# A change to a kernel

A Trainium2 kernel in raw Bass. Each change is traced through the code before it is run; then its result is given, and at the end why.

## The inputs

The reference program's inputs, by name, type and shape:

~~~text
x: float32 [8, 128, 256]
ctx_2048: float32 [8, 128, 256]
mask_1x1x2048x2048_if1: int32 [1, 1, 256, 256]
L0_attn_Wq: float32 [2048, 256]
L0_attn_bq: float32 [2048]
L0_attn_Wk: float32 [512, 256]
L0_attn_bk: float32 [512]
L0_attn_Wv: float32 [512, 256]
L0_attn_bv: float32 [512]
L0_attn_Wo: float32 [256, 2048]
L0_attn_bo: float32 [256]
L0_attn_key_weights: float32 [32]
L0_xattn_wq: float32 [128, 128]
L0_xattn_bq: float32 [128]
L0_xattn_wk: float32 [128, 128]
L0_xattn_bk: float32 [128]
L0_xattn_wv: float32 [128, 128]
L0_xattn_bv: float32 [128]
L0_xattn_wo: float32 [128, 128]
L0_xattn_bo: float32 [128]
L0_ffn_W_up: float32 [1024, 256]
L0_ffn_W_gate: float32 [1024, 256]
L0_ffn_W_down: float32 [256, 1024]
~~~

## The kernel

This version passes the check below. Parts that the changes do not touch are left out, as marked.

~~~python
from contextlib import ExitStack
import numpy as np
import concourse.bass as bass
from concourse import mybir
F32 = mybir.dt.float32
F16 = mybir.dt.float16
BF16 = mybir.dt.bfloat16
I32 = mybir.dt.int32
ALU = mybir.AluOpType
ACT = mybir.ActivationFunctionType
AX = mybir.AxisListType
B, S, D = 8, 128, 256
P = 128
KD = D // P
NH, NKV, HD = 32, 8, 64
GRP = NH // NKV
NPAIR = NKV // 2
XH, XC, XG = 16, 8, 4
XJ = XH // XG
T = D
TB = T // P
E = 1024
ET = E // P
NF = ET // 2
BIG = 1.0e30
MROW, MSCALE = 24, 256.0
HS = 1.0 / 32
EPS_LN, EPS_Q = 1e-5, 1e-8
HUGE = 2.0 ** 100
# ... lines 30 to 38 left out
NQKV = (NH + 2 * NKV) * HD
R_K, R_V, R_Q = 0, NKV * HD, 2 * NKV * HD
R_BO, R_XBV, R_KW = NQKV, NQKV + D, NQKV + D + P
WROW = NQKV + D + P + NH
SELF_SIGNALS = dict(
    ln1=3, rstd1=1, xn1=1, xres=1, xnT_ps=1, xnT=1,
    qkv_ps=6, rope_mul=10, biased=5, roped=5, hi=5, lo=5, kswap=1, v_sb=1,
    qkT_ps=6, qkT=6, s_ps=8, masked=32, expd=32, rsum=8, normed=8, pT_ps=8, pT=8, pv=8, oT=4, o_ps=1, x1=1)
CROSS_SIGNALS = dict(
    ln2=3, rstd2=1, xn2=1, xproj=3, xr_mul=4, xr_sum=2, xr_hi=2, xr_lo=2, xv=1, sel_ps=4, kst=2, qst=2, kz=4,
    nat_ps=16, xmax=16, mt=1, mt_ps=1, mrow=1, qaug=1, st_ps=16, xexp=16, xpv=16, oraw=4, bc_ps=4, bc=4, onorm=4,
    wo_ps=1, x2=1)
FFN_SIGNALS = dict(
    ln3=3, rstd3=1, xn3=1, x3T_ps=1, x3h=1, x3l=1,
    ff_ps=NF, ftanh=NF, fact=NF, fhid=NF, fh=NF, fl=NF, dn_ps=1, outt=1)
def body():
    o = []
    def add(text):
        for word in text.split():
            chain, step = word.split(".")
            name = step.rstrip("0123456789")
            o.append((chain, name, int(step[len(name):] or 0)))
    add("S.ln_stats F.ln_stats C.ln_stats S.ln_apply F.ln_apply C.ln_apply S.transpose_x S.qkv0 C.proj_k F.transpose_x S.qkv1 C.proj_v")
    add("S.rope0 F.low_x S.v_out C.rope_k S.bias0 S.qkv2 F.up_gate0 C.v_out C.proj_q S.rope1 S.bias1 F.up_gate1 F.tanh0")
    add("S.qkv3 C.spread0 S.high0 F.act0 C.rope_q S.low0 F.high0 F.tanh1 S.rope2 S.bias2 S.qkv4 C.spread1 C.spread2 C.spread3")
    add("S.transpose0 S.transpose1 F.up_gate2 S.high1 F.act1 F.low0 C.zero_k S.low1 S.transpose2 F.tanh2 F.high1")
    add("S.rope3 S.bias3 F.up_gate3 S.qkv5 C.scores0 C.scores1 C.max0 F.act2 F.low1 C.max1 S.high2 S.low2 S.transpose3 F.tanh3 F.high2")
    add("C.scores2 C.scores3 S.rope4 S.bias4 F.act3 F.low2 F.high3 C.max2 C.max3 S.high3 S.low3 S.transpose4 F.low3 F.down0")
    add("C.scores4 C.scores5 C.scores6 C.max4 C.max5 F.out0 C.scores7 C.max6 S.high4 S.low4 S.transpose5")
    for h in range(7, XH):
        if h + 1 < XH:
            add(f"C.scores{h + 1}")
        add(f"C.max{h}")
        if h == 9:
            add("S.scores0 S.mask0 S.exp0")
    add("C.max_pack0 C.max_transpose0 C.add_max0")
    for k in range(1, NKV + 3):
        h = 2 * (k - 1)
        g = (h - 6) // XJ
        done = h % XJ == 2 and g >= 0
        p = k - 2
        add(f"S.transpose_p{p}" if 0 <= p < NKV else "")
        add(f"S.scores{k}" if k < NKV else "")
        add(f"C.transposed{h}" if h < XH else "")
        add(f"S.copy_p{p}" if 0 <= p < NKV else "")
        add(f"C.out{g}" if done else "")
        add(f"S.recip{k - 1}" if k - 1 < NKV else "")
        add(f"S.mask{k}" if k < NKV else "")
        add(f"C.exp{h}" if h < XH else "")
        add(f"C.pv{h - 2}" if 0 <= h - 2 < XH else "")
        add(f"C.sums{g}" if done else "")
        add(f"C.transposed{h + 1}" if h < XH else "")
        add(f"S.pv{p}" if 0 <= p < NKV else "")
        add(f"C.pv{h - 1}" if 0 <= h - 2 < XH else "")
        add(f"S.exp{k}" if k < NKV else "")
        add(f"C.exp{h + 1}" if h < XH else "")
        add(f"C.recip{g} C.scale{g}" if done else "")
        if 0 <= p < NKV and p % 2:
            add(f"S.o_out{p // 2}")
        if k >= NKV - 1:
            add(f"S.wo{k - NKV + 1}")
    add("C.wo0 C.x2_out0 S.x1_out0")
    return o
BODY = body()
def steps_of(chains):
    return [step for step in BODY if step[0] in chains]
def first_steps():
    o = []
    for step in steps_of("S"):
        o.append(step)
        for after, n in (((("S", "scores", 0)), 0), (("S", "scores", 2), 1), (("S", "scores", 3), 2), (("S", "scores", 4), 3), (("S", "scores", 5), 4)):
            if step == after:
                o.append(("W", "weights", n))
    return o
def build(nc, x, ctx, mask_n, mask_t, w_qkv, w_o, rows, cols, xw, xwo, w_up, w_gate, w_down, c32, c16, out):
    with ExitStack() as st:
        def sb(name, shape, dt=F32):
            return st.enter_context(nc.sbuf_tensor(name, shape, dt))
        def sem(name):
            return st.enter_context(nc.semaphore(name))
# ... lines 119 to 121 left out
        colb = sb("colb", [P, 5])
        wqkv = sb("wqkv", [P, KD, NQKV])
        wo = sb("wo", [P, NPAIR, GRP, D])
        xw_sb = sb("xw_sb", [P, 5, P])
        xwo_sb = sb("xwo_sb", [P, XG, P])
        ffw = sb("ffw", [P, 3, KD * E])
# ... lines 128 to 141 left out
        def c(name):
            return k32[:, C32[name][0]:C32[name][1]]
# ... lines 144 to 162 left out
        x1 = sb("x1", [P, D])
        ctx_sb = sb("ctx_sb", [P, D])
        xn2 = sb("xn2", [P, T])
        st2, mv2, rs2 = sb("st2", [P, 6]), sb("mv2", [P, 3]), sb("rs2", [P, 1])
# ... lines 167 to 173 left out
        qaug = sb("qaug", [P, XG, T], F16)
        kz = sb("kz", [P, XG, XJ, T], F16)
        vaug = sb("vaug", [P, TB, XH, 32])
        xnm = sb("xnm", [P, XG, XJ, TB])
        mt = sb("mt", [P, TB, XG, P], F16)
        xpT = ffw[:, 0, 0:1024].rearrange("p (n m t) -> p n m t", n=2, m=TB)
        oraw = ffw[:, 0, 1024:2048].rearrange("p (g t) -> p g t", g=XG)
        bcs = ffw[:, 2, 0:512].rearrange("p (n t) -> p n t", n=2)
        x2 = ffw[:, 2, 512:768]
        xn3 = ffw[:, 2, 768:1024]
        st3, mv3, rs3 = sb("st3", [P, 6]), sb("mv3", [P, 3]), sb("rs3", [P, 1])
        x3 = ffw[:, 2, 1024:1280].bitcast(F16).rearrange("p (v k s) -> p v k s", v=2, k=KD)
        hid = ffw[:, 1, 1024:2048].bitcast(F16).rearrange("p (v e s) -> p v e s", v=2, e=ET)
        outt = ffw[:, 2, 1280:1536]
        PS = st.enter_context(nc.psum_tensor("PS", [P, 8, 512], F32))
        A = [PS[:, n, :] for n in range(4)]
        Bk = [PS[:, n, :] for n in range(4, 8)]
        def scores_bank(h):
            return Bk[h % 2 if h < 6 else (h - 4) % 4]
        QB = (A[0], A[1], A[3])
        fe = ffw[:, 1, 0:1024].rearrange("p (f n) -> p f n", f=NF)
        sg = {n: sem(n) for n in (*SELF_SIGNALS, *CROSS_SIGNALS, *FFN_SIGNALS)}
        per = {**SELF_SIGNALS, **CROSS_SIGNALS, **FFN_SIGNALS}
# ... lines 197 to 199 left out
        tabs, rbs, zeroed, nbs, ffsum, totals, scales, terns, pool_set, flagged = (
            sem(n) for n in ("tabs", "rbs", "zeroed", "nbs", "ffsum", "totals", "scales", "terns", "pool_set", "flagged"))
        passed = sem("passed")
        def wait(eng, name, b, k):
            v = b * per[name] + k
            if not (type(v) is int and v <= 0):
                eng.wait_ge(sg[name], v)
        block = st.enter_context(nc.Block())
        def run(steps, order, **batch):
            for chain, name, n in order:
                if name in steps[chain]:
                    steps[chain][name](batch[chain], n)
        def rounds(eng, steps):
            run(steps, steps_of("SC"), S=1, C=0)
            with eng.Fori(2, B) as i:
                run(steps, BODY, S=i, C=i - 1, F=i - 2)
            run(steps, steps_of("CF"), C=B - 1, F=B - 2)
            run(steps, steps_of("F"), F=B - 1)
        @block.sync
        def _(sp):
            sp.sem_inc(out_free, 1)
            sp.dma_start(x_sb[:], x[0]).then_inc(x_in, 16)
            sp.dma_start(k32[:], c32).then_inc(d_const, 16)
            sp.dma_start(wqkv[:, :, 0:2 * NKV * HD], w_qkv[:, :, 0:2 * NKV * HD]).then_inc(d_wkv, 16)
            sp.dma_start(wqkv[:, :, 2 * NKV * HD:], w_qkv[:, :, 2 * NKV * HD:]).then_inc(d_wq, 16)
            sp.dma_start(wo[:], w_o).then_inc(d_wo, 16)
            sp.dma_start(ctx_sb[:], ctx[0]).then_inc(ctx_in, 16)
            sp.wait_ge(sg["xn1"], 1)
            sp.wait_ge(sg["xres"], 1)
            sp.dma_start(x_sb[:], x[1]).then_inc(x_in, 16)
            def load_x(b):
                sp.wait_ge(sg["xn1"], b)
                sp.wait_ge(sg["xres"], b)
                src = x[b] if type(b) is int else x[bass.ds(b, 1)].rearrange("a p n -> (a p) n")
                sp.dma_start(x_sb[:], src).then_inc(x_in, 16)
            def load_ctx(b):
                sp.wait_ge(sg["xproj"], (b - 1) * 3 + 2)
                src = ctx[b] if type(b) is int else ctx[bass.ds(b, 1)].rearrange("a p n -> (a p) n")
                sp.dma_start(ctx_sb[:], src).then_inc(ctx_in, 16)
            def store(b):
                sp.wait_ge(sg["outt"], b + 1)
                dst = out[b] if type(b) is int else out[bass.ds(b, 1)].rearrange("a p n -> (a p) n")
                sp.dma_start(dst, outt[:]).then_inc(out_st, 16)
                sp.wait_ge(out_st, b * 16 + 16)
                sp.sem_inc(out_free, 1)
            load_x(2)
            load_ctx(1)
            with sp.Fori(2, B - 1) as i:
                load_x(i + 1)
                load_ctx(i)
                store(i - 2)
            load_ctx(B - 1)
            for b in range(B - 3, B):
                store(b)
        @block.tensor
        def _(pe):
            mm = nc.tensor.matmul
            def weights(_, n):
                if n == 2:
                    pe.wait_ge(zeroed, 1)
                    pe.wait_ge(ffsum, 4)
                    mm(Bk[0][:, 0:4], ones[:], small[:, 0:4], start=True, stop=True).then_inc(totals, 1)
# ... lines 262 to 268 left out
            def s_qkv(b, n):
                if n == 0:
                    wait(pe, "xnT", b, 1)
                    wait(pe, "masked", b, 0)
                    wait(pe, "x1", b, 0)
                    pe.wait_ge(d_wkv, 16)
                elif n == 2:
# ... lines 276 to 309 left out
            def s_transpose_p(b, g):
                wait(pe, "normed", b, g + 1)
                wait(pe, "pT", b, g) if g else wait(pe, "qkT", b, 6)
                for j in range(GRP):
                    last = nc.tensor.transpose(A[2][:, j * P:(j + 1) * P], ex[:, g % 2, j, :], ident)
                last.then_inc(sg["pT_ps"], 1)
            def s_pv(b, g):
# ... lines 317 to 323 left out
                mm(A[3][HD * e:HD * e + HD, :], v_sb[:, g * HD:(g + 1) * HD], pT[:, g % 2, :],
                   start=True, stop=True).then_inc(sg["pv"], 1)
            def s_wo(b, n):
                if n == 0:
                    pe.wait_ge(d_wo, 16)
                    wait(pe, "masked", b, NH - GRP)
                wait(pe, "oT", b, n + 1)
                for j in range(GRP):
                    last = mm(A[0][:, 0:D], oT[:, n, j, :], wo[:, n, j, :], start=(n == 0 and j == 0), stop=(n == NPAIR - 1 and j == GRP - 1))
                if n == NPAIR - 1:
                    last.then_inc(sg["o_ps"], 1)
            def c_proj_k(b, _):
                pe.wait_ge(d_x, 32)
                pe.wait_ge(ctx_in, b * 16 + 16)
                wait(pe, "x2", b, 0)
                for m in range(2):
                    last = mm(Bk[0][:, m * T:(m + 1) * T], xw_sb[:, 2 + m, :], ctx_sb[:], start=True, stop=True)
                last.then_inc(sg["xproj"], 1)
            def c_proj_v(b, _):
                for m in range(TB):
                    last = mm(Bk[1][:, m * P:(m + 1) * P], ctx_sb[:, m * P:(m + 1) * P], xw_sb[:, 4, :], start=True, stop=True)
                last.then_inc(sg["xproj"], 1)
            def c_proj_q(b, _):
                wait(pe, "xn2", b, 1)
                wait(pe, "xv", b, 1)
                for m in range(2):
                    last = mm(Bk[1][:, m * T:(m + 1) * T], xw_sb[:, m, :], xn2[:], start=True, stop=True)
                last.then_inc(sg["xproj"], 1)
            def c_spread(b, n):
                wait(pe, "xr_lo", b, n // 2 + 1)
                if n == 1:
                    wait(pe, "xr_mul", b, 4)
                elif n >= 2:
                    wait(pe, "kst", b, n - 1)
                for q in range(2):
                    hg = 2 * (n % 2) + q
                    for v, name in enumerate((("k_hi", "k_lo"), ("q_hi", "q_lo"))[n // 2]):
                        at = C16[name][0] + hg * P
                        last = mm(Bk[n % 2][:, q * T:(q + 1) * T], k16[:, at:at + P], xhl[:, n // 2, v, :], start=(v == 0), stop=(v == 1))
                last.then_inc(sg["sel_ps"], 1)
            hidden = {}
            def masked(dst, pairs, stop):
                mm(dst, bigi[:, 0, :], pairs, start=False, stop=False)
                mm(dst, bigi[:, 1, :], pairs, start=False, stop=False)
                return mm(dst, k16[:, P:2 * P], pairs, start=False, stop=stop)
            def c_scores(b, h):
                if h == 0:
                    wait(pe, "kz", b, XJ)
                    wait(pe, "qst", b, 2)
                elif 2 <= h < 6:
                    wait(pe, "xmax", b, h - 1)
                elif h >= 8:
                    wait(pe, "xmax", b, h - 3)
                elif h == 6:
                    wait(pe, "outt", b, 0)
                def products(hide):
                    for m in range(TB):
                        dst = scores_bank(h)[:, m * T:(m + 1) * T]
                        last = mm(dst, qst[:, h // XJ, m * P:(m + 1) * P], kz[:, h // XJ, h % XJ, :], start=True, stop=not hide)
                        if hide:
                            last = masked(dst, nbn[:, m, :], True)
                    last.then_inc(sg["nat_ps"], 1)
                with pe.If(hidden["any"]):
                    products(True)
                with pe.Else():
                    products(False)
            def c_max_transpose(b, _):
                wait(pe, "mt", b, 1)
                dst = Bk[2].bitcast(F16)
                for hg in range(XG):
                    for m in range(TB):
                        last = nc.tensor.transpose(dst[:, hg * T + m * P:hg * T + (m + 1) * P], mt[:, m, hg, :], ident16)
                last.then_inc(sg["mt_ps"], 1)
            def c_transposed(b, h):
                if h == 0:
                    wait(pe, "qaug", b, 1)
                elif h >= 2:
                    wait(pe, "xexp", b, h - 1)
                def products(hide):
                    for m in range(TB):
                        dst = Bk[2 + h % 2][:, m * T:(m + 1) * T]
                        k = kz[:, h // XJ, h % XJ, m * P:(m + 1) * P]
                        if hide:
                            mm(dst, k, qst[:, h // XJ, :], start=True, stop=False)
                            masked(dst, nbt[:, m, :], False)
                            last = mm(dst, k, mrow[:, h // XJ, :], start=False, stop=True)
                        else:
                            last = mm(dst, k, qaug[:, h // XJ, :], start=True, stop=True)
                    last.then_inc(sg["st_ps"], 1)
                with pe.If(hidden["any"]):
                    products(True)
                with pe.Else():
                    products(False)
            def c_pv(b, h):
                hg, j = h // XJ, h % XJ
                wait(pe, "xexp", b, h + 1)
# ... lines 420 to 424 left out
                last.then_inc(sg["xpv"], 1)
            def c_sums(b, hg):
                wait(pe, "oraw", b, hg + 1)
                mm(Bk[hg % 2][:, T:2 * T], c("selsum"), oraw[:, hg, :], start=True, stop=True).then_inc(sg["bc_ps"], 1)
            def c_wo(b, _):
                wait(pe, "onorm", b, XG)
                for hg in range(XG):
                    last = mm(Bk[0][:, 0:T], xwo_sb[:, hg, :], oraw[:, hg, :], start=(hg == 0), stop=(hg == XG - 1))
                last.then_inc(sg["wo_ps"], 1)
            def f_transpose_x(b, _):
                wait(pe, "xn3", b, 1)
                for k in range(KD):
                    last = nc.tensor.transpose(Bk[3][:, k * P:(k + 1) * P], xn3[:, k * P:(k + 1) * P], ident)
                last.then_inc(sg["x3T_ps"], 1)
# ... lines 439 to 451 left out
            def f_down(b, _):
                wait(pe, "fl", b, NF)
                for e in range(ET):
                    for v in range(2):
                        last = mm(Bk[2][:, 0:D], hid[:, v, e, :], tern[:, 2, e * D:(e + 1) * D],
                                  start=(e == 0 and v == 0), stop=(e == ET - 1 and v == 1))
                last.then_inc(sg["dn_ps"], 1)
            steps = dict(
                S=dict(transpose_x=s_transpose_x, qkv=s_qkv, transpose=s_transpose, scores=s_scores, transpose_p=s_transpose_p,
                       pv=s_pv, wo=s_wo),
                C=dict(proj_k=c_proj_k, proj_v=c_proj_v, proj_q=c_proj_q, spread=c_spread, scores=c_scores,
                       max_transpose=c_max_transpose, transposed=c_transposed, pv=c_pv, sums=c_sums, wo=c_wo),
                F=dict(transpose_x=f_transpose_x, up_gate=f_up_gate, down=f_down),
                W=dict(weights=weights))
            pe.wait_ge(d_const, 32)
            run(steps, first_steps(), S=0, W=0)
            pe.wait_ge(flagged, 1)
            pe.wait_ge(terns, 3)
            hidden["any"] = pe.value_load(flag[0:1, 0:1])
            rounds(pe, steps)
        @block.vector
        def _(dve):
            v = nc.vector
            def ln_stats(b, src, stt, mv, n):
                ln = f"ln{n}"
                v.bn_stats(stt[:], src[:]).then_inc(sg[ln], 1)
                wait(dve, ln, b, 1)
                dve.sem_inc(passed, 1)
                v.bn_aggr(mv[:, 0:2], stt[:]).then_inc(sg[ln], 1)
                wait(dve, ln, b, 2)
                v.tensor_scalar(mv[:, 2:3], mv[:, 1:2], EPS_LN, None, ALU.add).then_inc(sg[ln], 1)
            def ln_apply(b, src, mv, rs, dst, n):
                wait(dve, f"rstd{n}", b, 1)
                v.tensor_scalar(dst[:], src[:], mv[:, 0:1], rs[:], ALU.subtract, ALU.mult).then_inc(sg[f"xn{n}"], 1)
            def s_ln_stats(b, _):
                dve.wait_ge(x_in, b * 16 + 16)
                ln_stats(b, x_sb, st1, mv1, 1)
            def tables(r):
                if r == 0:
                    return (c("cos").rearrange("p (o d) -> p o d", o=1).to_broadcast([P, 8, HD]),
                            c("sin").rearrange("p (o d) -> p o d", o=1).to_broadcast([P, 8, HD]))
                return cq[:, 8 * (r - 1):8 * r, :], sq[:, 8 * (r - 1):8 * r, :]
            def rotate(r, src, dst, dst_b):
                cos, sin = tables(r)
                yield v.tensor_tensor(dst.rearrange("p (h d) -> p h d", d=HD), src.rearrange("p (h d) -> p h d", d=HD), cos, ALU.mult)
                yield v.tensor_tensor(dst_b.rearrange("p (h t d) -> p h t d", t=2, d=HD // 2),
                                      src.rearrange("p (h t d) -> p h t d", t=2, d=HD // 2)[:, :, ::-1, :],
                                      sin.rearrange("p h (t d) -> p h t d", t=2), ALU.mult)
            def s_v_out(b, _):
                wait(dve, "qkv_ps", b, 2)
                v.tensor_tensor(v_sb[:], QB[1], rowb[:, R_V:R_V + 512], ALU.add).then_inc(sg["v_sb"], 1)
# ... lines 503 to 517 left out
            def s_mask(b, g):
# ... lines 519 to 522 left out
                for j in range(GRP):
                    h = GRP * g + j
                    v.tensor_tensor_reduce(out=sm[:, g % 2, j, :], in0=A[g % 2][:, j * P:(j + 1) * P], in1=c("causal"),
                                           scale=1.0, scalar=3.0e38, op0=ALU.add, op1=ALU.min,
                                           accum_out=nmax[:, h:h + 1]).then_inc(sg["masked"], 1)
            def s_recip(b, g):
                wait(dve, "expd", b, GRP * (g + 1))
                v.reciprocal(rinv[:, GRP * g:GRP * (g + 1)], ssum[:, GRP * g:GRP * (g + 1)]).then_inc(sg["rsum"], 1)
            def s_x1_out(b, _):
                wait(dve, "o_ps", b, 1)
                wait(dve, "xres", b, 1)
                wait(dve, "x2", b, 0)
                v.tensor_tensor(x1[:], A[0][:, 0:D], xres[:], ALU.add).then_inc(sg["x1"], 1)
            def c_ln_stats(b, _):
                wait(dve, "x1", b, 1)
                ln_stats(b, x1, st2, mv2, 2)
            def rope_cross(b, n):
                bias = 2 * (1 - n)
                tab = ("xk_cos", "xk_sin") if n == 0 else ("xq_cos", "xq_sin")
                wait(dve, "xproj", b, (1, 3)[n])
                if n:
                    wait(dve, "xr_sum", b, 1)
                for m, dst in enumerate((xr_a, xr_b)):
                    v.scalar_tensor_tensor(out=dst[:], in0=Bk[n][:, m * T:(m + 1) * T], scalar=colb[:, bias + m:bias + m + 1],
                                           in1=c(tab[m]), op0=ALU.add, op1=ALU.mult).then_inc(sg["xr_mul"], 1)
                wait(dve, "xr_mul", b, 2 * n + 2)
                v.tensor_tensor(xr[:, n, :], xr_a[:], xr_b[:], ALU.add).then_inc(sg["xr_sum"], 1)
                wait(dve, "xr_sum", b, n + 1)
                v.tensor_copy(xhl[:, n, 0, :], xr[:, n, :]).then_inc(sg["xr_hi"], 1)
                wait(dve, "xr_hi", b, n + 1)
                v.tensor_tensor(xhl[:, n, 1, :], xr[:, n, :], xhl[:, n, 0, :], ALU.subtract).then_inc(sg["xr_lo"], 1)
            def c_v_out(b, _):
                wait(dve, "xproj", b, 2)
                v.tensor_tensor(vaug[:, :, :, 0:XC], Bk[1][:, 0:TB * P].rearrange("p (m h c) -> p m h c", m=TB, c=XC),
                                rowb[:, R_XBV:R_XBV + P].rearrange("p (o h c) -> p o h c", o=1, c=XC).to_broadcast([P, TB, XH, XC]),
                                ALU.add).then_inc(sg["xv"], 1)
            def c_zero_k(b, _):
                wait(dve, "kst", b, 2)
                for j in range(XJ):
                    r = slice(32 * j, 32 * j + 32)
                    v.tensor_copy(kz[r, :, j, :], kst[r, :, :]).then_inc(sg["kz"], 1)
            def c_max(b, h):
                wait(dve, "nat_ps", b, h + 1)
                v.tensor_reduce(xnm[:, h // XJ, h % XJ, :], scores_bank(h).rearrange("p (m t) -> p m t", m=TB), AX.X,
                                ALU.min).then_inc(sg["xmax"], 1)
            def c_max_pack(b, _):
                wait(dve, "xmax", b, XH)
                for m in range(TB):
                    last = v.tensor_scalar(mt[:, m, :, :].rearrange("p g (j r) -> p g j r", r=32)[:, :, :, MROW], xnm[:, :, :, m],
                                           -1.0 / MSCALE, None, ALU.mult)
                last.then_inc(sg["mt"], 1)
            def c_add_max(b, _):
                wait(dve, "mrow", b, 1)
                v.tensor_tensor(qaug[:], qst[:], mrow[:], ALU.add).then_inc(sg["qaug"], 1)
            def c_recip(b, hg):
                wait(dve, "bc_ps", b, hg + 1)
                if hg >= 2:
                    wait(dve, "onorm", b, hg - 1)
                v.reciprocal(bcs[:, hg % 2, :], Bk[hg % 2][:, T:2 * T]).then_inc(sg["bc"], 1)
            def c_x2_out(b, _):
                wait(dve, "wo_ps", b, 1)
                v.scalar_tensor_tensor(out=x2[:], in0=Bk[0][:, 0:T], scalar=colb[:, 4:5], in1=x1[:],
                                       op0=ALU.add, op1=ALU.add).then_inc(sg["x2"], 1)
            def f_ln_stats(b, _):
                wait(dve, "x2", b, 1)
                ln_stats(b, x2, st3, mv3, 3)
            def f_low_x(b, _):
                wait(dve, "x3h", b, 1)
                v.tensor_tensor(x3[:, 1], Bk[3][:, 0:D].rearrange("p (k s) -> p k s", k=KD), x3[:, 0], ALU.subtract).then_inc(sg["x3l"], 1)
            def f_act(b, n):
                u, g = Bk[2 + n % 2][:, 0:256], Bk[2 + n % 2][:, 256:512]
                wait(dve, "ftanh", b, n + 1)
                v.scalar_tensor_tensor(out=fe[:, n, :], in0=fe[:, n, :], scalar=1.0, in1=u, op0=ALU.add, op1=ALU.mult).then_inc(sg["fact"], 1)
                wait(dve, "fact", b, n + 1)
                v.scalar_tensor_tensor(out=fe[:, n, :], in0=fe[:, n, :], scalar=HS, in1=g, op0=ALU.mult, op1=ALU.mult).then_inc(sg["fhid"], 1)
            def f_low(b, n):
                wait(dve, "fh", b, n + 1)
                v.tensor_tensor(hid[:, 1, 2 * n:2 * n + 2, :], fe[:, n, :].rearrange("p (e s) -> p e s", s=P),
                                hid[:, 0, 2 * n:2 * n + 2, :], ALU.subtract).then_inc(sg["fl"], 1)
            def f_out(b, _):
                wait(dve, "dn_ps", b, 1)
                dve.wait_ge(out_free, b + 1)
                v.scalar_tensor_tensor(out=outt[:], in0=Bk[2][:, 0:D], scalar=small[:, 16:17], in1=x2[:],
                                       op0=ALU.mult, op1=ALU.add).then_inc(sg["outt"], 1)
            def weights(_, n):
                if n == 0:
# ... lines 609 to 613 left out
                    dve.wait_ge(nbs, 4)
                    v.tensor_reduce(small[:, 3:4], nbn[:], AX.XY, ALU.max).then_inc(ffsum, 1)
                elif n == 2:
                    dve.wait_ge(totals, 1)
# ... lines 618 to 627 left out
                for w in {2: (1,), 3: (2,), 4: (0,)}.get(n, ()):
                    v.tensor_scalar(tern[:, w, :], ffw[:, w, :], small[:, 12 + w:13 + w], None, ALU.is_lt).then_inc(scales, 1)
                    dve.wait_ge(scales, 5 + n)
                    v.scalar_tensor_tensor(out=tern[:, w, :], in0=ffw[:, w, :], scalar=small[:, 8 + w:9 + w], in1=tern[:, w, :],
                                           op0=ALU.is_gt, op1=ALU.subtract).then_inc(terns, 1)
            v.memset(ones[:], 1.0).then_inc(zeroed, 1)
            v.memset(half[:], -0.5).then_inc(pool_set, 1)
# ... lines 635 to 654 left out
                v.tensor_tensor(rowb[:, at:at + 512], rot[:, 0, :], rot_b[:, 0, :], ALU.add).then_inc(rbs, 1)
                n_rb += 1
                dve.wait_ge(rbs, n_rb)
            steps = dict(
                S=dict(ln_stats=s_ln_stats, ln_apply=lambda b, _: ln_apply(b, x_sb, mv1, rs1, xn1, 1), rope=s_rope, v_out=s_v_out,
                       low=s_low, mask=s_mask, recip=s_recip, x1_out=s_x1_out),
                C=dict(ln_stats=c_ln_stats, ln_apply=lambda b, _: ln_apply(b, x1, mv2, rs2, xn2, 2),
                       rope_k=lambda b, _: rope_cross(b, 0), rope_q=lambda b, _: rope_cross(b, 1), v_out=c_v_out, zero_k=c_zero_k,
                       max=c_max, max_pack=c_max_pack, add_max=c_add_max, recip=c_recip, x2_out=c_x2_out),
                F=dict(ln_stats=f_ln_stats, ln_apply=lambda b, _: ln_apply(b, x2, mv3, rs3, xn3, 3), low_x=f_low_x, act=f_act,
                       low=f_low, out=f_out),
                W=dict(weights=weights))
            run(steps, first_steps(), S=0, W=0)
            dve.wait_ge(terns, 3)
            rounds(dve, steps)
        @block.scalar
        def _(act):
            a = nc.scalar
            act.dma_start(rowb[:], rows.to_broadcast([P, WROW])).then_inc(d_row, 16)
            act.dma_start(colb[:], cols).then_inc(d_row, 16)
            act.dma_start(k16[:], c16).then_inc(d_const, 16)
            act.dma_start(maskn, mask_n).then_inc(d_mask, 16)
            act.dma_start(maskt, mask_t).then_inc(d_mask, 16)
            act.dma_start(ffw[:, 1, :], w_gate).then_inc(d_ffw[1], 16)
            act.dma_start(ffw[:, 2, :], w_down).then_inc(d_ffw[2], 16)
            act.dma_start(xw_sb[:], xw).then_inc(d_x, 16)
            act.dma_start(xwo_sb[:], xwo).then_inc(d_x, 16)
            def weights(_, n):
                if n == 0:
                    act.wait_ge(nbs, 2)
                    act.dma_start(ffw[:, 0, :], w_up).then_inc(d_ffw[0], 16)
                for w in {0: (1,), 1: (2, 0)}.get(n, ()):
                    act.wait_ge(d_ffw[w], 16)
                    a.activation(tern[:, w, :], ffw[:, w, :], ACT.Abs, accum_out=small[:, w:w + 1]).then_inc(ffsum, 1)
            def s_transpose_x(b, _):
                wait(act, "xnT_ps", b, 1)
                a.copy(xnT[:].rearrange("p k s -> p (k s)"), A[2][:, 0:D]).then_inc(sg["xnT"], 1)
# ... lines 692 to 697 left out
            def s_transpose(b, n):
                wait(act, "qkT_ps", b, n + 1)
                dst = kT[:, 4 * n:4 * n + 4].rearrange("p g v s -> p (g v s)") if n < 2 else \
                    qT[:, 8 * (n - 2):8 * (n - 1)].rearrange("p h s -> p (h s)")
                a.copy(dst, A[2].bitcast(F16)).then_inc(sg["qkT"], 1)
            def s_exp(b, g):
                if g >= 2:
                    wait(act, "pT_ps", b, g - 1)
                for j in range(GRP):
                    h = GRP * g + j
                    wait(act, "masked", b, h + 1)
                    a.activation(ex[:, g % 2, j, :], sm[:, g % 2, j, :], ACT.Exp, bias=nmax[:, h:h + 1], scale=-1.0,
                                 accum_out=ssum[:, h:h + 1]).then_inc(sg["expd"], 1)
            def s_copy_p(b, g):
                wait(act, "pT_ps", b, g + 1)
                if g >= 2:
                    wait(act, "pv", b, g - 1)
                a.copy(pT[:, g % 2, :], A[2]).then_inc(sg["pT"], 1)
            def s_o_out(b, n):
                wait(act, "pv", b, 2 * n + 2)
                a.copy(oT[:, n].rearrange("p j s -> p (j s)"), A[3]).then_inc(sg["oT"], 1)
            def c_spread(b, n):
                wait(act, "sel_ps", b, n + 1)
                m = n % 2
                dst = (kst, qst)[n // 2][:, 2 * m:2 * m + 2, :].rearrange("p g t -> p (g t)")
                if n < 2:
                    a.activation(dst, Bk[m], ACT.Identity, bias=c("kcol")).then_inc(sg["kst"], 1)
                else:
                    a.copy(dst, Bk[m]).then_inc(sg["qst"], 1)
            def c_max_transpose(b, _):
                wait(act, "mt_ps", b, 1)
                a.copy(mrow[:].rearrange("p g t -> p (g t)"), Bk[2].bitcast(F16)).then_inc(sg["mrow"], 1)
            def c_exp(b, h):
                wait(act, "st_ps", b, h + 1)
                if h >= 2:
                    wait(act, "xpv", b, h - 1)
                a.activation(ffw[:, 0, 512 * (h % 2):512 * (h % 2) + 512], Bk[2 + h % 2], ACT.Exp, scale=-1.0).then_inc(sg["xexp"], 1)
            def c_out(b, hg):
                wait(act, "xpv", b, XJ * (hg + 1))
                a.copy(oraw[:, hg, :], Bk[hg % 2][:, 0:T]).then_inc(sg["oraw"], 1)
            def f_transpose_x(b, _):
                wait(act, "x3T_ps", b, 1)
                a.copy(x3[:, 0], Bk[3][:, 0:D].rearrange("p (k s) -> p k s", k=KD)).then_inc(sg["x3h"], 1)
            def f_tanh(b, n):
                wait(act, "ff_ps", b, n + 1)
                a.activation(fe[:, n, :], Bk[2 + n % 2][:, 0:256], ACT.Tanh, scale=small[:, 18:19]).then_inc(sg["ftanh"], 1)
            def f_high(b, n):
                wait(act, "fhid", b, n + 1)
                a.copy(hid[:, 0, 2 * n:2 * n + 2, :], fe[:, n, :].rearrange("p (e s) -> p e s", s=P)).then_inc(sg["fh"], 1)
            steps = dict(
                S=dict(transpose_x=s_transpose_x, high=s_high, transpose=s_transpose, exp=s_exp, copy_p=s_copy_p, o_out=s_o_out),
                C=dict(spread=c_spread, max_transpose=c_max_transpose, exp=c_exp, out=c_out),
                F=dict(transpose_x=f_transpose_x, tanh=f_tanh, high=f_high),
                W=dict(weights=weights))
            run(steps, first_steps(), S=0, W=0)
            act.wait_ge(scales, 4)
            rounds(act, steps)
        @block.gpsimd
        def _(pool):
            g_ = nc.gpsimd
            pool.wait_ge(pool_set, 1)
            pool.wait_ge(d_row, 32)
            pool.wait_ge(zeroed, 1)
            def power(b, mv, rs, n):
                wait(pool, f"ln{n}", b, 3)
                g_.tensor_tensor(rs[:], mv[:, 2:3], half[:], ALU.pow).then_inc(sg[f"rstd{n}"], 1)
            def s_ln_stats(b, _):
                power(b, mv1, rs1, 1)
            def s_ln_apply(b, _):
                pool.wait_ge(x_in, b * 16 + 16)
                wait(pool, "x1", b, 0)
                g_.tensor_tensor(xres[:], x_sb[:], rowb[:, R_BO:R_BO + D], ALU.add).then_inc(sg["xres"], 1)
            def s_bias(b, r):
                wait(pool, "rope_mul", b, 2 * r + 2)
                at = R_K if r == 0 else R_Q + 512 * (r - 1)
                g_.tensor_tensor(rot_b[:, r % 2, :], rot_b[:, r % 2, :], rowb[:, at:at + 512], ALU.add).then_inc(sg["biased"], 1)
                wait(pool, "biased", b, r + 1)
                g_.tensor_tensor(rot[:, r % 2, :], rot[:, r % 2, :], rot_b[:, r % 2, :], ALU.add).then_inc(sg["roped"], 1)
            def s_recip(b, g):
                wait(pool, "rsum", b, g + 1)
                r = rinv[:, GRP * g:GRP * (g + 1)].rearrange("p (j o) -> p j o", o=1).to_broadcast([P, GRP, P])
                g_.tensor_tensor(ex[:, g % 2], ex[:, g % 2], r, ALU.mult).then_inc(sg["normed"], 1)
            def c_scale(b, hg):
                wait(pool, "bc", b, hg + 1)
                g_.tensor_tensor(oraw[:, hg, :], oraw[:, hg, :], bcs[:, hg % 2, :], ALU.mult).then_inc(sg["onorm"], 1)
            steps = dict(
                S=dict(ln_stats=s_ln_stats, ln_apply=s_ln_apply, bias=s_bias, recip=s_recip),
                C=dict(ln_stats=lambda b, _: power(b, mv2, rs2, 2), scale=c_scale),
                F=dict(ln_stats=lambda b, _: power(b, mv3, rs3, 3)),
                W={})
            run(steps, first_steps(), S=0, W=0)
            rounds(pool, steps)
def constants():
    f = np.float32
    c32 = np.zeros((P, W32), f)
    def put(name, a):
        c32[:, C32[name][0]:C32[name][1]] = a
    put("ident", np.eye(P, dtype=f))
    s = np.arange(P)
    put("causal", np.where(s[None, :] > s[:, None], f(BIG), f(0)))
    inv = (f(1) / f(10000.0) ** (np.arange(0, HD, 2, dtype=f) / f(HD))).astype(f)
    ang = np.arange(S, dtype=f)[:, None] * inv[None, :]
    put("cos", np.concatenate([np.cos(ang), np.cos(ang)], 1))
    put("sin", np.concatenate([-np.sin(ang), np.sin(ang)], 1))
    rd = XC // 2
    th = (f(1) / f(10000.0) ** (np.arange(0, rd, 2, dtype=f) / f(rd))).astype(f)
    ang = (np.arange(T, dtype=f)[:, None] * th[None, :]).T
    cosx, sinx = np.ones((XC, T), f), np.zeros((XC, T), f)
    cosx[0:2], cosx[2:4] = np.cos(ang), np.cos(ang)
    sinx[0:2], sinx[2:4] = -np.sin(ang), np.sin(ang)
    cosx, sinx = np.tile(cosx, (XH, 1)), np.tile(sinx, (XH, 1))
    put("xk_cos", cosx)
    put("xk_sin", sinx)
    scale = f(-1.0 / np.sqrt(XC))
    put("xq_cos", cosx * scale)
    put("xq_sin", sinx * scale)
    row = np.arange(P)
    put("kcol", np.where(row % 32 == MROW, f(MSCALE), f(0))[:, None])
    put("selsum", np.where(row[:, None] == 32 * (row[None, :] // 32) + XC, f(1), f(0)))
    c16 = np.zeros((P, W16), np.float16)
    c16[:, 0:P] = np.eye(P)
    c16[:, P:2 * P] = 10000.0 * np.eye(P)
    for name, slots in (("k_hi", (0, 2)), ("k_lo", (1,)), ("q_hi", (0, 1)), ("q_lo", (2,))):
        for hg in range(XG):
            for j in range(XJ):
                for r in slots:
                    for d in range(XC):
                        c16[(hg * XJ + j) * XC + d, C16[name][0] + hg * P + 32 * j + XC * r + d] = 1.0
    return c32, c16
def kernel(**inputs):
# ... lines 828 to 830 left out
    def tiles(w):
        k, n = w.shape
        return w.reshape(k // P, P, n).transpose(1, 0, 2)
# ... lines 834 to 858 left out
    aps = {k: nc.dram_tensor(f"in_{k}", v.shape, mybir.dt.from_np(v.dtype), kind="ExternalInput").ap() for k, v in arrays.items()}
    out = nc.dram_tensor("out_0", (B, S, D), F32, kind="ExternalOutput").ap()
# ... lines 861 to 864 left out
~~~

## The check

Each version is built for the chip and then run in the instruction-level simulator with its race detector on. The run must end, and the outputs must be finite and agree with the reference within bounds. A version can fail by a data race, a semaphore race, a deadlock, NaN or inf, wrong values, a read of memory that it has not written, or a refusal by the build. The simulator fills memory that was never written with NaN and refuses most reads of bytes that still belong to an earlier tile. The race detector takes semaphore waits and drains, with what follows from them, as order. Queue order serves between TensorE's matmuls and transposes, except in the row-tile case below; on another engine it does not order a compute instruction's write after an earlier compute instruction's read, whatever the distance. It also counts as data races, when nothing orders them, two engines on one PSUM bank and 32-partition quadrant, reads included; two matmuls from different row tiles of one tiling mode into one bank and quadrant; and two Pool instructions in which different Q7 cores both read or both write the same 16 partitions, the cores being counted from each operand's start partition. A wait on an engine's compute instruction covers its earlier compute instructions. Most reads of SBUF or PSUM bytes last written under another tensor's name are refused, padding included.

## Change 1, to the kernel above

~~~diff
--- before.py
+++ after.py
@@ -47,7 +47,7 @@
 CROSS_SIGNALS = dict(
     ln2=3, rstd2=1, xn2=1, xproj=3, xr_mul=4, xr_sum=2, xr_hi=2, xr_lo=2, xv=1, sel_ps=4, kst=2, qst=2, kz=4,
     nat_ps=16, xmax=16, mt=1, mt_ps=1, mrow=1, qaug=1, st_ps=16, xexp=16, xpv=16, oraw=4, bc_ps=4, bc=4, onorm=4,
-    wo_ps=1, x2=1)
+    wo_ps=1, x1r=1, x2=1)
 FFN_SIGNALS = dict(
     ln3=3, rstd3=1, xn3=1, x3T_ps=1, x3h=1, x3l=1,
     ff_ps=NF, ftanh=NF, fact=NF, fhid=NF, fh=NF, fl=NF, dn_ps=1, outt=1)
@@ -58,46 +58,51 @@
             chain, step = word.split(".")
             name = step.rstrip("0123456789")
             o.append((chain, name, int(step[len(name):] or 0)))
-    add("S.ln_stats F.ln_stats C.ln_stats S.ln_apply F.ln_apply C.ln_apply S.transpose_x S.qkv0 C.proj_k F.transpose_x S.qkv1 C.proj_v")
-    add("S.rope0 F.low_x S.v_out C.rope_k S.bias0 S.qkv2 F.up_gate0 C.v_out C.proj_q S.rope1 S.bias1 F.up_gate1 F.tanh0")
-    add("S.qkv3 C.spread0 S.high0 F.act0 C.rope_q S.low0 F.high0 F.tanh1 S.rope2 S.bias2 S.qkv4 C.spread1 C.spread2 C.spread3")
-    add("S.transpose0 S.transpose1 F.up_gate2 S.high1 F.act1 F.low0 C.zero_k S.low1 S.transpose2 F.tanh2 F.high1")
-    add("S.rope3 S.bias3 F.up_gate3 S.qkv5 C.scores0 C.scores1 C.max0 F.act2 F.low1 C.max1 S.high2 S.low2 S.transpose3 F.tanh3 F.high2")
-    add("C.scores2 C.scores3 S.rope4 S.bias4 F.act3 F.low2 F.high3 C.max2 C.max3 S.high3 S.low3 S.transpose4 F.low3 F.down0")
-    add("C.scores4 C.scores5 C.scores6 C.max4 C.max5 F.out0 C.scores7 C.max6 S.high4 S.low4 S.transpose5")
-    for h in range(7, XH):
-        if h + 1 < XH:
-            add(f"C.scores{h + 1}")
-        add(f"C.max{h}")
-        if h == 9:
-            add("S.scores0 S.mask0 S.exp0")
-    add("C.max_pack0 C.max_transpose0 C.add_max0")
+    first = [
+        "S.ln_stats C.transposed0 C.transposed1 S.ln_apply C.exp0 C.exp1 S.transpose_x S.qkv0",
+        "C.pv0 C.transposed2 S.rope0 S.bias0 C.pv1 C.transposed3 S.qkv1 C.exp2 C.exp3 S.v_out S.qkv2",
+        "C.pv2 C.transposed4 C.pv3 C.transposed5 S.rope1 S.bias1 C.exp4 S.high0 C.exp5 S.low0 S.qkv3",
+        "C.pv4 C.transposed6 C.out0 C.pv5 C.transposed7 S.transpose0 C.sums0 S.rope2 S.bias2 C.exp6 C.recip0 C.scale0 S.high1 C.exp7 "
+        "S.low1 S.qkv4 S.transpose1",
+        "C.pv6 C.transposed8 C.pv7 C.transposed9 S.transpose2 S.rope3 S.bias3 C.exp8 S.high2 C.exp9 S.low2 S.qkv5",
+        "C.pv8 C.transposed10 C.out1 C.pv9 C.transposed11 S.transpose3 C.sums1 S.rope4 S.bias4 C.exp10 C.recip1 C.scale1 S.high3 C.exp11 "
+        "S.low3 K.ln_stats",
+        "C.pv10 C.transposed12 C.pv11 C.transposed13 S.transpose4 C.exp12 S.high4 C.exp13 S.low4 K.ln_apply",
+        "C.pv12 C.transposed14 C.out2 C.pv13 C.transposed15 C.sums2 S.scores0 C.exp14 S.mask0 C.recip2 C.scale2 C.exp15 S.transpose5",
+        "C.pv14 C.pv15 C.out3 C.sums3 S.exp0 C.recip3 C.scale3 C.wo C.x2_out",
+    ]
+    for row in first:
+        add(row)
+    beside = [
+        "F.ln_stats K.proj_k",
+        "K.rope_k F.ln_apply K.proj_v F.transpose_x K.v_out F.low_x K.spread0 K.proj_q",
+        "F.up_gate0 K.rope_q F.up_gate1 F.tanh0 K.spread1 K.spread2 K.spread3",
+        "F.act0 K.zero_k F.high0 F.tanh1 F.up_gate2 K.scores0 F.act1 F.low0",
+        "K.scores1 K.max0 F.high1 F.tanh2 K.scores2 K.max1 F.up_gate3 F.act2 F.low1",
+        "K.scores3 K.max2 F.high2 F.tanh3 K.scores4 K.max3 F.act3 F.low2 K.scores5 K.max4",
+        "F.high3 F.low3 K.max5 F.down F.out K.scores6 K.scores7 K.scores8",
+        "K.max6 K.scores9 K.max7 K.scores10 K.max8 K.scores11",
+        "K.max9 K.scores12 K.max10 K.scores13 K.max11 K.scores14",
+        "K.max12 K.scores15 K.max13 K.max14 K.max15 K.max_pack K.max_transpose K.add_max",
+    ]
     for k in range(1, NKV + 3):
-        h = 2 * (k - 1)
-        g = (h - 6) // XJ
-        done = h % XJ == 2 and g >= 0
         p = k - 2
         add(f"S.transpose_p{p}" if 0 <= p < NKV else "")
         add(f"S.scores{k}" if k < NKV else "")
-        add(f"C.transposed{h}" if h < XH else "")
+        row = beside[k - 1].split()
+        cut = (len(row) + 1) // 2
         add(f"S.copy_p{p}" if 0 <= p < NKV else "")
-        add(f"C.out{g}" if done else "")
         add(f"S.recip{k - 1}" if k - 1 < NKV else "")
         add(f"S.mask{k}" if k < NKV else "")
-        add(f"C.exp{h}" if h < XH else "")
-        add(f"C.pv{h - 2}" if 0 <= h - 2 < XH else "")
-        add(f"C.sums{g}" if done else "")
-        add(f"C.transposed{h + 1}" if h < XH else "")
+        add(" ".join(row[:cut]))
         add(f"S.pv{p}" if 0 <= p < NKV else "")
-        add(f"C.pv{h - 1}" if 0 <= h - 2 < XH else "")
         add(f"S.exp{k}" if k < NKV else "")
-        add(f"C.exp{h + 1}" if h < XH else "")
-        add(f"C.recip{g} C.scale{g}" if done else "")
         if 0 <= p < NKV and p % 2:
             add(f"S.o_out{p // 2}")
+        add(" ".join(row[cut:]))
         if k >= NKV - 1:
             add(f"S.wo{k - NKV + 1}")
-    add("C.wo0 C.x2_out0 S.x1_out0")
+    add("S.x1_out")
     return o
 BODY = body()
 def steps_of(chains):
@@ -180,6 +185,7 @@
         oraw = ffw[:, 0, 1024:2048].rearrange("p (g t) -> p g t", g=XG)
         bcs = ffw[:, 2, 0:512].rearrange("p (n t) -> p n t", n=2)
         x2 = ffw[:, 2, 512:768]
+        x1r = ffw[:, 2, 1536:1792]
         xn3 = ffw[:, 2, 768:1024]
         st3, mv3, rs3 = sb("st3", [P, 6]), sb("mv3", [P, 3]), sb("rs3", [P, 1])
         x3 = ffw[:, 2, 1024:1280].bitcast(F16).rearrange("p (v k s) -> p v k s", v=2, k=KD)
@@ -210,11 +216,11 @@
                 if name in steps[chain]:
                     steps[chain][name](batch[chain], n)
         def rounds(eng, steps):
-            run(steps, steps_of("SC"), S=1, C=0)
+            run(steps, steps_of("SK"), S=1, K=0)
             with eng.Fori(2, B) as i:
-                run(steps, BODY, S=i, C=i - 1, F=i - 2)
-            run(steps, steps_of("CF"), C=B - 1, F=B - 2)
-            run(steps, steps_of("F"), F=B - 1)
+                run(steps, BODY, S=i, K=i - 1, C=i - 2, F=i - 2)
+            run(steps, steps_of("KCF"), K=B - 1, C=B - 2, F=B - 2)
+            run(steps, steps_of("CF"), C=B - 1, F=B - 1)
         @block.sync
         def _(sp):
             sp.sem_inc(out_free, 1)
@@ -332,24 +338,24 @@
                     last = mm(A[0][:, 0:D], oT[:, n, j, :], wo[:, n, j, :], start=(n == 0 and j == 0), stop=(n == NPAIR - 1 and j == GRP - 1))
                 if n == NPAIR - 1:
                     last.then_inc(sg["o_ps"], 1)
-            def c_proj_k(b, _):
+            def k_proj_k(b, _):
                 pe.wait_ge(d_x, 32)
                 pe.wait_ge(ctx_in, b * 16 + 16)
                 wait(pe, "x2", b, 0)
                 for m in range(2):
                     last = mm(Bk[0][:, m * T:(m + 1) * T], xw_sb[:, 2 + m, :], ctx_sb[:], start=True, stop=True)
                 last.then_inc(sg["xproj"], 1)
-            def c_proj_v(b, _):
+            def k_proj_v(b, _):
                 for m in range(TB):
                     last = mm(Bk[1][:, m * P:(m + 1) * P], ctx_sb[:, m * P:(m + 1) * P], xw_sb[:, 4, :], start=True, stop=True)
                 last.then_inc(sg["xproj"], 1)
-            def c_proj_q(b, _):
+            def k_proj_q(b, _):
                 wait(pe, "xn2", b, 1)
                 wait(pe, "xv", b, 1)
                 for m in range(2):
                     last = mm(Bk[1][:, m * T:(m + 1) * T], xw_sb[:, m, :], xn2[:], start=True, stop=True)
                 last.then_inc(sg["xproj"], 1)
-            def c_spread(b, n):
+            def k_spread(b, n):
                 wait(pe, "xr_lo", b, n // 2 + 1)
                 if n == 1:
                     wait(pe, "xr_mul", b, 4)
@@ -366,7 +372,7 @@
                 mm(dst, bigi[:, 0, :], pairs, start=False, stop=False)
                 mm(dst, bigi[:, 1, :], pairs, start=False, stop=False)
                 return mm(dst, k16[:, P:2 * P], pairs, start=False, stop=stop)
-            def c_scores(b, h):
+            def k_scores(b, h):
                 if h == 0:
                     wait(pe, "kz", b, XJ)
                     wait(pe, "qst", b, 2)
@@ -387,7 +393,7 @@
                     products(True)
                 with pe.Else():
                     products(False)
-            def c_max_transpose(b, _):
+            def k_max_transpose(b, _):
                 wait(pe, "mt", b, 1)
                 dst = Bk[2].bitcast(F16)
                 for hg in range(XG):
@@ -459,8 +465,9 @@
             steps = dict(
                 S=dict(transpose_x=s_transpose_x, qkv=s_qkv, transpose=s_transpose, scores=s_scores, transpose_p=s_transpose_p,
                        pv=s_pv, wo=s_wo),
-                C=dict(proj_k=c_proj_k, proj_v=c_proj_v, proj_q=c_proj_q, spread=c_spread, scores=c_scores,
-                       max_transpose=c_max_transpose, transposed=c_transposed, pv=c_pv, sums=c_sums, wo=c_wo),
+                K=dict(proj_k=k_proj_k, proj_v=k_proj_v, proj_q=k_proj_q, spread=k_spread, scores=k_scores,
+                       max_transpose=k_max_transpose),
+                C=dict(transposed=c_transposed, pv=c_pv, sums=c_sums, wo=c_wo),
                 F=dict(transpose_x=f_transpose_x, up_gate=f_up_gate, down=f_down),
                 W=dict(weights=weights))
             pe.wait_ge(d_const, 32)
@@ -531,9 +538,9 @@
             def s_x1_out(b, _):
                 wait(dve, "o_ps", b, 1)
                 wait(dve, "xres", b, 1)
-                wait(dve, "x2", b, 0)
+                wait(dve, "x1r", b, 0)
                 v.tensor_tensor(x1[:], A[0][:, 0:D], xres[:], ALU.add).then_inc(sg["x1"], 1)
-            def c_ln_stats(b, _):
+            def k_ln_stats(b, _):
                 wait(dve, "x1", b, 1)
                 ln_stats(b, x1, st2, mv2, 2)
             def rope_cross(b, n):
@@ -551,27 +558,27 @@
                 v.tensor_copy(xhl[:, n, 0, :], xr[:, n, :]).then_inc(sg["xr_hi"], 1)
                 wait(dve, "xr_hi", b, n + 1)
                 v.tensor_tensor(xhl[:, n, 1, :], xr[:, n, :], xhl[:, n, 0, :], ALU.subtract).then_inc(sg["xr_lo"], 1)
-            def c_v_out(b, _):
+            def k_v_out(b, _):
                 wait(dve, "xproj", b, 2)
                 v.tensor_tensor(vaug[:, :, :, 0:XC], Bk[1][:, 0:TB * P].rearrange("p (m h c) -> p m h c", m=TB, c=XC),
                                 rowb[:, R_XBV:R_XBV + P].rearrange("p (o h c) -> p o h c", o=1, c=XC).to_broadcast([P, TB, XH, XC]),
                                 ALU.add).then_inc(sg["xv"], 1)
-            def c_zero_k(b, _):
+            def k_zero_k(b, _):
                 wait(dve, "kst", b, 2)
                 for j in range(XJ):
                     r = slice(32 * j, 32 * j + 32)
                     v.tensor_copy(kz[r, :, j, :], kst[r, :, :]).then_inc(sg["kz"], 1)
-            def c_max(b, h):
+            def k_max(b, h):
                 wait(dve, "nat_ps", b, h + 1)
                 v.tensor_reduce(xnm[:, h // XJ, h % XJ, :], scores_bank(h).rearrange("p (m t) -> p m t", m=TB), AX.X,
                                 ALU.min).then_inc(sg["xmax"], 1)
-            def c_max_pack(b, _):
+            def k_max_pack(b, _):
                 wait(dve, "xmax", b, XH)
                 for m in range(TB):
                     last = v.tensor_scalar(mt[:, m, :, :].rearrange("p g (j r) -> p g j r", r=32)[:, :, :, MROW], xnm[:, :, :, m],
                                            -1.0 / MSCALE, None, ALU.mult)
                 last.then_inc(sg["mt"], 1)
-            def c_add_max(b, _):
+            def k_add_max(b, _):
                 wait(dve, "mrow", b, 1)
                 v.tensor_tensor(qaug[:], qst[:], mrow[:], ALU.add).then_inc(sg["qaug"], 1)
             def c_recip(b, hg):
@@ -581,8 +588,8 @@
                 v.reciprocal(bcs[:, hg % 2, :], Bk[hg % 2][:, T:2 * T]).then_inc(sg["bc"], 1)
             def c_x2_out(b, _):
                 wait(dve, "wo_ps", b, 1)
-                v.scalar_tensor_tensor(out=x2[:], in0=Bk[0][:, 0:T], scalar=colb[:, 4:5], in1=x1[:],
-                                       op0=ALU.add, op1=ALU.add).then_inc(sg["x2"], 1)
+                wait(dve, "x1r", b, 1)
+                v.tensor_tensor(x2[:], Bk[0][:, 0:T], x1r[:], ALU.add).then_inc(sg["x2"], 1)
             def f_ln_stats(b, _):
                 wait(dve, "x2", b, 1)
                 ln_stats(b, x2, st3, mv3, 3)
@@ -658,9 +665,10 @@
             steps = dict(
                 S=dict(ln_stats=s_ln_stats, ln_apply=lambda b, _: ln_apply(b, x_sb, mv1, rs1, xn1, 1), rope=s_rope, v_out=s_v_out,
                        low=s_low, mask=s_mask, recip=s_recip, x1_out=s_x1_out),
-                C=dict(ln_stats=c_ln_stats, ln_apply=lambda b, _: ln_apply(b, x1, mv2, rs2, xn2, 2),
-                       rope_k=lambda b, _: rope_cross(b, 0), rope_q=lambda b, _: rope_cross(b, 1), v_out=c_v_out, zero_k=c_zero_k,
-                       max=c_max, max_pack=c_max_pack, add_max=c_add_max, recip=c_recip, x2_out=c_x2_out),
+                K=dict(ln_stats=k_ln_stats, ln_apply=lambda b, _: ln_apply(b, x1, mv2, rs2, xn2, 2),
+                       rope_k=lambda b, _: rope_cross(b, 0), rope_q=lambda b, _: rope_cross(b, 1), v_out=k_v_out, zero_k=k_zero_k,
+                       max=k_max, max_pack=k_max_pack, add_max=k_add_max),
+                C=dict(recip=c_recip, x2_out=c_x2_out),
                 F=dict(ln_stats=f_ln_stats, ln_apply=lambda b, _: ln_apply(b, x2, mv3, rs3, xn3, 3), low_x=f_low_x, act=f_act,
                        low=f_low, out=f_out),
                 W=dict(weights=weights))
@@ -716,7 +724,7 @@
             def s_o_out(b, n):
                 wait(act, "pv", b, 2 * n + 2)
                 a.copy(oT[:, n].rearrange("p j s -> p (j s)"), A[3]).then_inc(sg["oT"], 1)
-            def c_spread(b, n):
+            def k_spread(b, n):
                 wait(act, "sel_ps", b, n + 1)
                 m = n % 2
                 dst = (kst, qst)[n // 2][:, 2 * m:2 * m + 2, :].rearrange("p g t -> p (g t)")
@@ -724,7 +732,7 @@
                     a.activation(dst, Bk[m], ACT.Identity, bias=c("kcol")).then_inc(sg["kst"], 1)
                 else:
                     a.copy(dst, Bk[m]).then_inc(sg["qst"], 1)
-            def c_max_transpose(b, _):
+            def k_max_transpose(b, _):
                 wait(act, "mt_ps", b, 1)
                 a.copy(mrow[:].rearrange("p g t -> p (g t)"), Bk[2].bitcast(F16)).then_inc(sg["mrow"], 1)
             def c_exp(b, h):
@@ -746,7 +754,8 @@
                 a.copy(hid[:, 0, 2 * n:2 * n + 2, :], fe[:, n, :].rearrange("p (e s) -> p e s", s=P)).then_inc(sg["fh"], 1)
             steps = dict(
                 S=dict(transpose_x=s_transpose_x, high=s_high, transpose=s_transpose, exp=s_exp, copy_p=s_copy_p, o_out=s_o_out),
-                C=dict(spread=c_spread, max_transpose=c_max_transpose, exp=c_exp, out=c_out),
+                K=dict(spread=k_spread, max_transpose=k_max_transpose),
+                C=dict(exp=c_exp, out=c_out),
                 F=dict(transpose_x=f_transpose_x, tanh=f_tanh, high=f_high),
                 W=dict(weights=weights))
             run(steps, first_steps(), S=0, W=0)
@@ -777,15 +786,21 @@
                 wait(pool, "rsum", b, g + 1)
                 r = rinv[:, GRP * g:GRP * (g + 1)].rearrange("p (j o) -> p j o", o=1).to_broadcast([P, GRP, P])
                 g_.tensor_tensor(ex[:, g % 2], ex[:, g % 2], r, ALU.mult).then_inc(sg["normed"], 1)
+            def k_ln_apply(b, _):
+                wait(pool, "x1", b, 1)
+                wait(pool, "x2", b, 0)
+                g_.tensor_tensor(x1r[:], x1[:], colb[:, 4:5].to_broadcast([P, D]), ALU.add).then_inc(sg["x1r"], 1)
             def c_scale(b, hg):
                 wait(pool, "bc", b, hg + 1)
                 g_.tensor_tensor(oraw[:, hg, :], oraw[:, hg, :], bcs[:, hg % 2, :], ALU.mult).then_inc(sg["onorm"], 1)
             steps = dict(
                 S=dict(ln_stats=s_ln_stats, ln_apply=s_ln_apply, bias=s_bias, recip=s_recip),
-                C=dict(ln_stats=lambda b, _: power(b, mv2, rs2, 2), scale=c_scale),
+                K=dict(ln_stats=lambda b, _: power(b, mv2, rs2, 2), ln_apply=k_ln_apply),
+                C=dict(scale=c_scale),
                 F=dict(ln_stats=lambda b, _: power(b, mv3, rs3, 3)),
                 W={})
             run(steps, first_steps(), S=0, W=0)
+            pool.wait_ge(terns, 3)
             rounds(pool, steps)
 def constants():
     f = np.float32
~~~

### Trace

1. The diff, in order.
   - CROSS_SIGNALS: adds `x1r=1`, so a semaphore `x1r`.
   - `body()`: new step order. Chain K takes the first half of the cross block (`ln_stats` to `add_max`). C keeps transposed, exp, pv, out, sums, recip, scale, wo and x2_out. S order also moves (`S.transpose5` after `S.scores0`, `S.transpose1` after `S.low1`).
   - `x1r = ffw[:, 2, 1536:1792]`: a new view.
   - `rounds`: prologue S=1,K=0; loop S=i,K=i-1,C=i-2,F=i-2; then KCF, then CF.
   - PE: renames and a split of the step table.
   - DVE: `s_x1_out` waits `x1r` instead of `x2`; `c_x2_out` waits `x1r` and reads it in place of `colb` and `x1`.
   - ACT: renames and a split.
   - Pool: new `k_ln_apply` writing `x1r`; `pool.wait_ge(terns, 3)` before `rounds`.

2. `x1r` bytes. `ffw` is [P, 3, 2048]. In plane 2, `bcs` holds 0:512, `x2` 512:768, `xn3` 768:1024, `x3` 1024:1280, `outt` 1280:1536. The range 1536:1792 overlaps none of them. The plane first holds w_down, read by ACT (Abs) and DVE (tern). Pool's new `pool.wait_ge(terns, 3)` stands before the first `k_ln_apply`, and the terns follow the Abs through the totals. All views belong to `ffw`, so the name agrees.

3. Operands of the new Pool add. `x1`, `colb[:, 4:5].to_broadcast([P, D])` and `x1r` are all in SBUF, so the rule that GpSimd cannot reach PSUM is kept. `colb` comes by DMA on `d_row`, and Pool starts with `pool.wait_ge(d_row, 32)`. `c_x2_out` has one PSUM input, `Bk[0]`, and one in SBUF. Legal.

4. Does `s_x1_out` overwrite `x1` too early, now that its wait on `x2` is gone? Readers of `x1` are DVE bn_stats, DVE ln_apply and Pool `k_ln_apply`. The Pool read is covered by `wait(dve, "x1r", b, 0)`. The DVE read in ln_apply increments `xn2`; PE waits for that in `k_proj_q`, and `rope_q` then waits `xproj` 3 on DVE before `x1_out`. The bn_stats read is covered by the `ln2` wait. Every reader is ordered.

5. Are K's buffers overwritten while C still reads them? In round i, K of i-1 starts on PE at `k_proj_k`, which has `wait(pe, "x2", b, 0)`, value i-1. That count is reached by `c_x2_out` of batch i-2, listed in row 8, before K.proj_k. The writes to `vaug`, `kst`, `qst`, `kz`, `mrow` and `qaug` all descend from `xproj`. No overlap with C of i-2.

6. Banks between K and F. `scores_bank` for h=0..5 is Bk[0] or Bk[1]; from h=6 it also takes Bk[2] and Bk[3], which F uses. At h=6, `wait(pe, "outt", b, 0)` with b=i-1 needs F of i-2 finished, and `F.out` is listed before `K.scores6`. For h=8 (Bk[0]) the wait is xmax 5, the max of h=4. C's opening `transposed0` into Bk[2] waits `qaug`, which follows the `mrow` copy. These hold.

7. C's order on PE and ACT, first trips. `exp2` needs st_ps 3 and xpv 1: transposed2 and pv0 are listed before it. `exp3` needs st_ps 4 and xpv 2: transposed3 and pv1 are listed before it. `transposed4` needs xexp 3, listed earlier. `sums0` needs oraw 1, `out0` needs xpv 4, and pv3 precedes it. The pattern repeats to `pv15`. The lines of `c_pv` on reuse of Bk[0] by pv8 are left out.

8. S reordering. `S.scores0` now precedes `S.transpose5`; the waits of `s_scores` are left out, as are those of `s_high` for `high1` ahead of `transpose1`. `s_transpose_p` waits for qkT 6 itself at g=0, which leaves room for an earlier wait in `s_scores`, but the printed lines do not settle it. No verdict rests here.

9. Pool's queue in one round. Its steps in list order are: `K.ln_stats` (row 5), `K.ln_apply` (row 6), `C.scale2` (row 7), `C.scale3` (row 8), with `C.scale0` and `C.scale1` in rows 3 and 5, before K.ln_stats. GpSimd's queue is strict FIFO, as the Trainium skill's PSUM page states, and a wait on the issuing engine holds what follows it in the stream. Question: can `k_ln_apply` pass where it stands? It has:
   `wait(pool, "x1", b, 1)`
   `wait(pool, "x2", b, 0)`
   with b = K's batch.

10. Values. In the prologue K=0, so v = 0 and the x2 wait is skipped; `x1` reaches 1 from S=0. `x1r` becomes 1. C does not run in the prologue, so `x2` is still 0. In the loop's first trip i=2: K=1, C=0, F=0. `k_ln_apply` waits x1 >= 2 (S=1 ran in the prologue, met) and x2 >= 1*1+0 = 1. Who raises `x2` to 1? Only `c_x2_out` of batch 0, in row 8 of this same round.

11. What that needs. `c_x2_out` waits `wo_ps` 1; `c_wo` has `wait(pe, "onorm", b, XG)`, so onorm >= 4 for batch 0. `onorm` is raised once by each `c_scale` on Pool: scale0 and scale1 bring 2. scale2 and scale3 stand behind `K.ln_apply` in Pool's program. Pool therefore waits for x2 = 1, PE for onorm = 4, and DVE at `c_x2_out` for wo_ps; onorm stays at 2. The cycle is Pool(x2) to DVE(wo_ps) to PE(onorm) to Pool.

12. Can anything break it? No other line increments `x2` or `onorm`. The wait has a loop-variable value, so `wait` emits it (`type(v) is int` is false there, and the value is 1 regardless). Other engines cannot issue Pool's work. In a middle trip, i=5, the wait is x2 >= 4 with x2 at 3, the same shape; in the KCF tail it is x2 >= 7 with x2 at 6. DVE's `recip2` also has `wait(dve, "onorm", b, 1)`, met by scale0, but `recip3` needs onorm 2, also met, so the stall is exactly at scale2.

13. Weighing. The stall of Pool in the first loop trip is certain on every schedule, because it rests on program order alone. No race was found in the printed lines before it: `x1`, `x1r`, the banks and K's buffers are ordered. The unseen waits of step 8 could only add an earlier stall of the same kind, as far as the printed order goes. The forecast is a hang: Pool waits for `x2` ahead of the scale steps that `x2` depends on.

Verdict before the run: it deadlocks (chance of passing: 3 in 100).

### Result

The version deadlocked.

~~~text
DeadlockException: Deadlock detected!
simulate(): machine quiescent with 24 timeline(s) still parked — deadlock:
  Core 0: PL waits for DVE, DVE waits for PE, PE waits for PL.
  The program has branches, so an instruction said to be still to come may never run.
  Core 0: PL is stuck at I-5109 (TensorTensor, kernel.py:792): x2 (Sem155) is 0 and must be >= 1. DVE I-3681 (TensorTensor, kernel.py:592) would add 1, but comes 1 instruction after I-3680, where DVE is stuck; 2 more instructions would add to it.
  Core 0: DVE is stuck at I-3680 (EventSemaphore, just before kernel.py:592): wo_ps (Sem153) is 0 and must be >= 1. PE I-1439 (Matmult, kernel.py:438) would add 1, but co
~~~

## Trying a fix

Steps 9 to 12 found this. I-5109 is Pool's `k_ln_apply` add, short of `x2` >= 1. DVE I-3680 lacks `wo_ps`. PE's line is cut, but its missing `onorm` count comes from Pool's later `scale2` and `scale3`. Since `x1r` has one buffer, the wait must stay; Pool needs a later place, such as `K.proj_k`.

~~~diff
--- before.py
+++ after.py
@@ -796,5 +796,5 @@
             steps = dict(
                 S=dict(ln_stats=s_ln_stats, ln_apply=s_ln_apply, bias=s_bias, recip=s_recip),
-                K=dict(ln_stats=lambda b, _: power(b, mv2, rs2, 2), ln_apply=k_ln_apply),
+                K=dict(ln_stats=lambda b, _: power(b, mv2, rs2, 2), proj_k=k_ln_apply),
                 C=dict(scale=c_scale),
                 F=dict(ln_stats=lambda b, _: power(b, mv3, rs3, 3)),
~~~

Pool now issues all four scales before it waits for `x2`, so `onorm` reaches 4 and `c_x2_out` can run. The kept wait protects `x1r`; its next reader is a round later, and `s_x1_out`, last in the list, still finds `x1r` raised. The prologue also holds `K.proj_k`, so batch 0 is served. The counts stay one per batch. The main risk is a race the hang hid, perhaps through a left-out wait in `c_pv` or `f_up_gate`. Chance of passing: 84 in 100.

The patched version passed the check.

The run confirms that this place ends the ring and that no second fault shows in the simulator; the patched version was not run on a chip. The patch cures the fault. "The wait must stay" is false for the new place: in the loop and the KCF tail, Pool's earlier `F.ln_stats` waits for `ln3`, which DVE raises after `c_x2_out`. The add gives up its place ahead of the last two scales. A second `x1r` buffer was another possible mend.

## Why change 1 failed

The rule that decides it comes from the code: Pool runs its step list in order, so a wait holds every later Pool step. The Trainium skill's PSUM page also calls GpSimd's queue strict FIFO.

Before the change, DVE read `x1` itself in `c_x2_out`, and the `x2` wait that guarded `x1` stood in `s_x1_out`, at the end of the round, behind all the scales.

The cycle lies in in-order queues and semaphore values, so a chip would likely hang too (not run).

The trace in hindsight. The forecast was right, by the real cause. Steps 9 to 11 decided it, and their counts hold. Row numbers there count from 0.

One false phrase, step 12: "the stall is exactly at scale2". Pool is stuck in `k_ln_apply`, the TensorTensor waiting for `x2`; scale2 is merely the first scale step held behind it. Step 9 also gives its list as all of Pool's steps in a round, but it names only those of K and C; the S and F steps that it omits do not change the cycle.

Steps 7 and 8 touched left-out lines and set them aside. Step 13's remark that those could "only add an earlier stall" was a guess. The message shows no such earlier stall, and the patched version passed with the same S order, so that doubt is settled for the simulator.

To carry over. When a step is added to or moved in an in-order engine's list, check that no increment its waits need depends, directly or through other engines, on a later step of that same engine, in this round or a later one.
